# Graph network: one relational layer, then five edge-attention layers on sorted edges

A Trainium2 kernel in raw Bass, and a series of changes to it. Each change is traced through the code, then its result is given.

The kernel first sorts 103125 edges by destination node: it loops over 75 groups of 11 × 125 edges with three rotating buffer slots, and the vector engine builds one-hot masks that the tensor engine multiplies into a histogram in PSUM bank 6. A prefix over that histogram gives each node its first slot, and a second pass over the groups computes every edge's position, to which the gpsimd engine scatters the payload in DRAM. Meanwhile the input is normalised, and a table of relation-specific projections is written block by block by the scalar queue. Afterwards sorted edge data is loaded back, the relational layer gathers table rows, and five attention layers follow. Each engine runs its own instruction stream; counting semaphores order them, and the `Order` helper counts an engine's own steps for dependences within that engine.

## The inputs

The reference program's inputs, by name, type and shape:

~~~text
x: float32 [3125, 64]
src: int32 [103125]
dst: int32 [103125]
edge_attr_16: float32 [103125, 16]
edge_type_8: int32 [103125]
edge_weight1: float32 [103125, 1]
L0_gnn_weight: float32 [8, 64, 64]
L0_gnn_h_bias: float32 [64]
L0_gnn_loop_weight: float32 [64, 64]
L1_gnn_weights: float32 [5, 64, 128]
L1_gnn_biases: float32 [5, 64]
L1_gnn_edge_ws: float32 [5, 128, 16]
L1_gnn_edge_bs: float32 [5, 128]
L1_gnn_atts: float32 [5, 2, 128]
~~~

## The kernel

This version passes the check below. Parts that the changes do not touch are left out, as marked.

~~~python
from contextlib import ExitStack, contextmanager
import concourse.bass as bass
from concourse import mybir
ALU = mybir.AluOpType
ACT = mybir.ActivationFunctionType
AX = mybir.AxisListType.X
F32 = mybir.dt.float32
BF16 = mybir.dt.bfloat16
I32 = mybir.dt.int32
U16 = mybir.dt.uint16
P = 128
N, D = 3125, 64
NB = (N + P - 1) // P
NPAD = NB * P
NFULL = N // P
NREST = N - NFULL * P
E = 103125
R = 8
EF = 16
LAYERS, HEADS = 5, 2
NEG_SLOPE = 0.2
LN_EPS = 1e-5
BIG = 1e30
TE, KE = 125, 11
GE = E // (TE * KE)
BUF3 = 3
assert GE * TE * KE == E and GE % BUF3 == 0
G = 8
NG = 104
NT = NG * G
SL = NT * P
GS = G * P
assert NT >= (E + (P - 1) * NB) // P + 1
TURN = 26
NIT = NG // TURN
assert NIT * TURN == NG
NRB = G
TURNS = 4
W_PAY = EF + 4
UNITS = W_PAY // TURNS
ACC = 100
PER_BANK = 5
BANK = 512
NBANK = NB // PER_BANK
EA1 = EF + 1
LOOP = D + HEADS * EA1
XC = HEADS * D + 2 * HEADS
LB = 8
LH = LB // 2
PER_LAYER = 216
FILL_ROWS = SL // P // 16
SB = (NB + 3) // 4
HB = ((NB + 7) // 8, (NB + 3) // 8)
TC = (NT + P - 1) // P
CHUNKS = [(c, min(P, NT - c * P)) for c in range(TC)]
NODE_BATCHES = [(b, min(4, NB - b)) for b in range(0, NB, 4)]
class Order:
    def __init__(self, eng, sem):
        self.eng, self.sem, self.base, self.n = eng, sem, 0, 0
    def step(self, ins):
        self.n += 1
        ins.then_inc(self.sem, 1)
    def settle(self):
        self.eng.wait_ge(self.sem, self.base + self.n)
    def link(self, ins):
        self.step(ins)
        self.settle()
    @contextmanager
    def loop(self, count, per):
        base, n = self.base, self.n
        with self.eng.Fori(0, count) as i:
            self.base, self.n = base + n + i * per, 0
            yield i
            assert self.n == per, (self.n, per)
        self.base, self.n = base, n + count * per
def build_gnn(nc, x, src, dst, edge_attr_16, edge_type_8, edge_weight1, L0_gnn_weight, L0_gnn_h_bias,
              L0_gnn_loop_weight, L1_gnn_weights, L1_gnn_biases, L1_gnn_edge_ws, L1_gnn_edge_bs, L1_gnn_atts, out):
    def dram(name, shape, dt=F32):
        return nc.dram_tensor(name, shape, dt, kind="Internal").ap()
# ... lines 80 to 89 left out
    with ExitStack() as ctx:
        def sb(name, shape, dt=F32, where=ctx):
            return where.enter_context(nc.sbuf_tensor(name, shape, dt))
        def sem(name):
            return ctx.enter_context(nc.semaphore(name))
        ps = ctx.enter_context(nc.psum_tensor("ps", [P, 8, BANK], F32))
# ... lines 96 to 111 left out
        mean = sb("mean", [P, NB])
        var = sb("var", [P, NB])
        w_ext = sb("w_ext", [D, LAYERS, XC])
        edge_w = sb("edge_w", [HEADS * EA1, LAYERS, D])
        bias_out = sb("bias_out", [P, LAYERS, D])
        att_bias = sb("att_bias", [P, LAYERS, HEADS])
        with ExitStack() as prep:
            rows16 = sb("rows16", [GE, 2, KE * TE], U16, prep)
            edge_c = sb("edge_c", [TE, 6, GE, KE], F32, prep)
            iota16 = sb("iota16", [P, P], BF16, prep)
            edge_parts = sb("edge_parts", [TE, 2, GE, KE], BF16, prep)
            lo_hot = sb("lo_hot", [TE, BUF3, KE, P], BF16, prep)
            hi_hot = sb("hi_hot", [TE, BUF3, KE, NB], BF16, prep)
            payload = sb("payload", [TE, BUF3, KE * W_PAY], F32, prep)
            snap = sb("snap", [P, BUF3, KE + 1, NB], F32, prep)
            picked = sb("picked", [TE, KE, NB], F32, prep)
            base_at = sb("base_at", [TE, KE], F32, prep)
            pos = sb("pos", [TE, BUF3, KE], I32, prep)
            hist = sb("hist", [P, NB], F32, prep)
            before = sb("before", [P, P], F32, prep)
# ... lines 132 to 232 left out
        sj_picked = picked_n[:, 0:LH * G * HEADS * NB].rearrange("p (q u h b) -> p q u h b", q=LH, u=G, h=HEADS)
        tmp_nodes = picked_n[:, 0:NB * D].rearrange("p (b d) -> p b d", d=D)
        scores, running, total = scores_all[:], run_total[:, 0], run_total[:, 1]
        consts_ready = sem("consts_ready")
        dve_steps = sem("dve_steps")
        act_steps = sem("act_steps")
        pe_steps = sem("pe_steps")
        pool_steps = sem("pool_steps")
        prep_over = sem("prep_over")
        slots_tiled = sem("slots_tiled")
        edges_in = sem("edges_in")
        x_in = sem("x_in")
        rows_out = sem("rows_out")
        edge_rows_ready = sem("edge_rows_ready")
        edge_cols_ready = sem("edge_cols_ready")
        edge_turned = sem("edge_turned")
        edge_turn_used = sem("edge_turn_used")
        hist_onehots = sem("hist_onehots")
        hist_used = sem("hist_used")
        hist_read = sem("hist_read")
        prefix_done = sem("prefix_done")
        scat = [sem(f"scat{q}") for q in range(BUF3)]
        rows_in = [sem(f"rows_in{q}") for q in range(BUF3)]
        pos_onehots = sem("pos_onehots")
        pos_masks = sem("pos_masks")
        counts_ready = sem("counts_ready")
        snap_ready = sem("snap_ready")
        looked_up = sem("looked_up")
        pos_ready = sem("pos_ready")
        back_in = [sem(f"back_in{q}") for q in range(2)]
        back_used = sem("back_used")
        ea_out = [sem(f"ea_out{q}") for q in range(2)]
        staged = sem("staged")
        gathered = [sem(f"gathered{j}") for j in range(TURN)]
        sums_ready = sem("sums_ready")
        sums_used = sem("sums_used")
        hT_turned = sem("hT_turned")
        w0_in = sem("w0_in")
        h_ready = sem("h_ready")
        loop_done = sem("loop_done")
        acc_read = sem("acc_read")
        back_packed = sem("back_packed")
        back_turned = sem("back_turned")
        block_ready = sem("block_ready")
        row_cols_ready = sem("row_cols_ready")
        tiles_ready = sem("tiles_ready")
        tiles_iota = sem("tiles_iota")
        proj_done = sem("proj_done")
        tab0_out = sem("tab0_out")
        tab0_staged = sem("tab0_staged")
        off_ready = sem("off_ready")
        var_ready = sem("var_ready")
        std_ready = sem("std_ready")
        w1_in = sem("w1_in")
# ... lines 287 to 351 left out
        def by_tile(line):
            whole = (NT // P) * P * P
            return (line[0:whole].rearrange("(c t e) -> t c e", t=P, e=P),
                    line[whole:SL].rearrange("(t e) -> t e", e=P))
        def bank(b, rows, cols, start=0):
            return ps[0:rows, b, start:start + cols]
        def acc_all(c0, c1):
            return ps[:, 0:NBANK, 0:PER_BANK * ACC].rearrange("p k (b c) -> p k b c", c=ACC)[:, :, :, c0:c1]
        @block.gpsimd
        def _(pool):
# ... lines 362 to 373 left out
            nc.gpsimd.memset(empty_slots[:], 0.0)
            nc.gpsimd.memset(x_res[:, NFULL, :], 0.0).then_inc(consts_ready, 1)
            pool.wait_ge(init_out, 32)
            def arrived(semaphore, value):
                pool.wait_ge(semaphore, value)
                order.settle()
                order.step(nc.gpsimd.tensor_tensor(gate[:], gate[:], gate[:], ALU.add))
            with order.loop(GE // BUF3, BUF3) as i:
                for q in range(BUF3):
                    arrived(pos_ready, i * BUF3 + q + 1)
                    for k in range(KE):
                        pool.indirect_dma_start(
                            slots, bass.IndirectOffsetOnAxis(ap=pos[:, q, k:k + 1], axis=0),
                            payload[:, q, k * W_PAY:(k + 1) * W_PAY], None).then_inc(scat[q], 16)
            pool.wait_ge(prep_over, 1)
            nc.gpsimd.iota(iota_tile[:], [[1, G], [G, NG]], base=0, channel_multiplier=0,
                           allow_small_or_imprecise_dtypes=True).then_inc(tiles_iota, 1)
            def gather(table, ring_rows, it):
                for j in range(TURN):
                    arrived(staged, it * TURN + j + 1)
                    for t in range(j * G, (j + 1) * G):
                        pool.indirect_dma_start(
                            ring_rows[:, t, :], None, table,
                            bass.IndirectOffsetOnAxis(ap=idx_stage[:, t:t + 1], axis=0),
                        ).then_inc(gathered[j], 16)
            pool.wait_ge(tab0_out, 16 * (NB + 1))
            with order.loop(NIT, TURN) as i:
                gather(tab0_rows, ring0, i)
            with order.loop(LAYERS, 2 + NG) as l:
                arrived(fill_ready, l + 1)
                for b in range(NB):
                    pool.indirect_dma_start(
                        fill_dram, bass.IndirectOffsetOnAxis(ap=start_row[:, b:b + 1], axis=0),
                        node_terms[:, b, :], None).then_inc(fill_out, 16)
                arrived(tab1_out, l * 16 + 16)
                with order.loop(NIT, TURN) as i:
                    gather(tab1, ring_rows, (l + 1) * NIT + i)
        @block.sync
        def _(sp):
            sp.dma_start(edge_i[:, 0, :], dst.rearrange("(g k) -> g k", g=GE)).then_inc(edges_in, 16)
            sp.dma_start(edge_i[:, 1, :], src.rearrange("(g k) -> g k", g=GE)).then_inc(edges_in, 16)
            sp.dma_start(edge_i[:, 2, :], edge_type_8.rearrange("(g k) -> g k", g=GE)).then_inc(edges_in, 16)
            sp.dma_start(edge_t[:, 0, :, :].rearrange("g k e -> g (k e)"),
                         edge_weight1.rearrange("(g k) o -> g (k o)", g=GE)).then_inc(edges_in, 16)
            sp.wait_ge(consts_ready, 1)
            sp.dma_start(x_res[:, 0:NFULL, :], nodes_in[0]).then_inc(x_in, 16)
            sp.dma_start(x_res[0:NREST, NFULL, :], nodes_in[1]).then_inc(x_in, 16)
            sp.dma_start(w_types[:].rearrange("i (r o) -> i r o", r=R),
                         L0_gnn_weight.rearrange("r i o -> i r o")).then_inc(w0_in, 16)
# ... lines 423 to 425 left out
            sp.dma_start(slots.rearrange("(p r c) w -> p r (c w)", p=P, c=4),
                         empty_slots[:].rearrange("p c w -> p (c w)").unsqueeze(1)
                         .to_broadcast([P, SL // (4 * P), 4 * W_PAY])).then_inc(init_out, 16)
            sp.dma_start(fill_dram[0:SL].rearrange("(p a r) c -> p a (r c)", p=P, r=FILL_ROWS),
                         empty_fill[:].rearrange("p r c -> p (r c)").unsqueeze(1)
                         .to_broadcast([P, SL // P // FILL_ROWS, FILL_ROWS * 4])).then_inc(init_out, 16)
            sp.wait_ge(edge_rows_ready, 2)
            sp.dma_start(rows_dram.rearrange("g a k -> g (a k)"),
# ... lines 434 to 439 left out
                    sp.wait_ge(payload_free, i * BUF3 + q + 1)
                    sp.dma_start(row_in[:, q, :, :].rearrange("p a k -> p (a k)"),
                                 rows_flat[bass.ds((i * BUF3 + q) * (2 * KE * TE), 2 * KE * TE)]
                                 .partition_broadcast(P)).then_inc(rows_in[q], 16)
                    sp.dma_start(payload[:, q, :].rearrange("e (k w) -> e k w", w=W_PAY)[:, :, 0:EF],
                                 edge_attr_16.rearrange("(g k e) f -> g e k f", k=KE, e=TE)
                                 [bass.ds(i * BUF3 + q, 1)].rearrange("o e k f -> (o e) k f")
                                 ).then_inc(rows_in[q], 16)
            sp.wait_ge(prep_over, 1)
            sp.wait_ge(tab0_out, 16 * (NB + 1))
            with sp.Fori(0, NRB // 2) as i:
                for q in range(2):
                    sp.wait_ge(back_packed, (i * 2 + q + 1) * UNITS)
                    sp.dma_start(back[:, q, :],
                                 slots_by_row[bass.ds(i * 2 + q, 1)].rearrange("o g c -> (o g) c")).then_inc(back_in[q], 16)
            sp.wait_ge(w1_zeroed, 1)
            sp.dma_start(w_ext[:, :, 0:HEADS * D], L1_gnn_weights.rearrange("l i o -> i l o")).then_inc(w1_in, 16)
            sp.dma_start(edge_nat[:], L1_gnn_edge_ws.rearrange("l c f -> c l f")).then_inc(w1_in, 16)
            sp.dma_start(bias_out[:], L1_gnn_biases.rearrange("l c -> (l c)").partition_broadcast(P)).then_inc(w1_in, 16)
            with nc.allow_non_contiguous_dma(reason="small weights, turned"):
                sp.dma_start(edge_bias[:], L1_gnn_edge_bs.rearrange("l c -> c l")).then_inc(w1_in, 16)
                for h in range(HEADS):
                    for side in range(2):
                        sp.dma_start(att[h * D:(h + 1) * D, :, side * HEADS + h],
                                     L1_gnn_atts[:, h, side * D:(side + 1) * D].rearrange("l c -> c l")).then_inc(w1_in, 16)
# ... lines 465 to 467 left out
                    sp.dma_start(edge_w[h * EA1 + EF:(h + 1) * EA1, :, :],
                                 L1_gnn_edge_bs[:, h * D:(h + 1) * D].unsqueeze(0)).then_inc(w1_in, 16)
            sp.wait_ge(edge_att_ready, 1)
            for k in range(G):
                sp.dma_start(edge_att8[k * EF:(k + 1) * EF, k, :], edge_att[:]).then_inc(edge_att8_in, 16)
            sp.wait_ge(keys_ready, 1)
            whole, left = by_tile(lo_dram)
# ... lines 475 to 479 left out
            def load_features(turns, i, j):
                sp.wait_ge(ea_used, turns * TURN + j + 1)
                sp.dma_start(ea_in_sb[:, j % 2, :],
                             ea_dram[:, bass.ds(i * (TURN * G * EF) + j * G * EF, G * EF)]).then_inc(ea_in[j % 2], 16)
            lo_rows = lo_dram.rearrange("(g s) -> g s", g=NG)
            sp.wait_ge(keys_out, 32)
            sp.wait_ge(ea_out[0], 16 * (NRB // 2 + 1))
            sp.wait_ge(ea_out[1], 16 * (NRB // 2 + 1))
            with sp.Fori(0, NIT) as i:
                for j in range(TURN):
# ... lines 490 to 512 left out
            sp.wait_ge(x_done, 1)
            sp.dma_start(out[0:NFULL * P].rearrange("(b p) d -> p b d", p=P), x_res[:, 0:NFULL, :]).then_inc(out_done, 16)
            sp.dma_start(out[NFULL * P:N], x_res[0:NREST, NFULL, :]).then_inc(out_done, 16)
            sp.wait_ge(out_done, 32)
        @block.tensor
        def _(pe):
            order = Order(pe, pe_steps)
            pe.wait_ge(consts_ready, 1)
            pe.wait_ge(edge_cols_ready, 1)
            for k in range(KE):
                if k >= 2:
                    pe.wait_ge(edge_turn_used, k - 1)
                for a in range(6):
                    mm = nc.tensor.transpose(bank(k % 2, TE, GE, a * GE), edge_t[:, a, k, :], ident[0:GE, 0:GE])
                mm.then_inc(edge_turned, 1)
            nc.tensor.matmul(bank(6, P, NB), zeros16[:, 0:P], zeros16[:, 0:NB],
                             start=True, stop=True).then_inc(hist_used, BUF3)
            with pe.Fori(0, GE // BUF3) as i:
                for q in range(BUF3):
                    pe.wait_ge(hist_onehots, i * BUF3 + q + 1)
                    for k in range(KE):
                        mm = nc.tensor.matmul(bank(6, P, NB), lo_hot[:, q, k, :], hi_hot[:, q, k, :],
                                              start=False, stop=True, skip_group_check=True)
                    mm.then_inc(hist_used, 1)
            pe.wait_ge(hist_read, 1)
            nc.tensor.matmul(bank(7, P, NB), before[:], hist[:], start=True, stop=True)
            nc.tensor.matmul(bank(7, P, NB, 32), ones[:], hist[:], start=True, stop=True).then_inc(prefix_done, 1)
            def positions(i):
                for q in range(BUF3):
                    pe.wait_ge(pos_onehots, i * BUF3 + q + 1)
                    nc.tensor.matmul(bank(q, P, (KE + 1) * NB), zeros16[:, 0:P], zeros16[:, 0:(KE + 1) * NB],
                                     start=True, stop=True)
                    for k in range(KE):
                        mm = nc.tensor.matmul(
                            bank(q, P, (KE - k) * NB, (k + 1) * NB).rearrange("p (a b) -> p a b", b=NB),
                            lo_hot[:, q, k, :], hi_hot[:, q, k:k + 1, :].to_broadcast([TE, KE - k, NB]),
                            start=False, stop=True, skip_group_check=True)
                    mm.then_inc(counts_ready, 1)
                    pe.wait_ge(pos_masks, i * BUF3 + q + 1)
                    for k in range(KE):
                        nc.tensor.matmul(bank(3 + q, TE, 1, KE * NB + k), same[:, q, k, :], ones16[0:TE, :],
                                         start=True, stop=True)
                    pe.wait_ge(snap_ready, i * BUF3 + q + 2)
                    for k in range(KE):
                        mm = nc.tensor.matmul(bank(3 + q, TE, NB, k * NB), lo_hotT[:, q, k, :],
                                              snap[:, q, k, :], start=True, stop=True)
                    mm.then_inc(looked_up, 1)
            positions(0)
            pe.wait_ge(w0_in, 48)
            pe.wait_ge(h_ready, 1)
            for n, (b0, nb) in enumerate(NODE_BATCHES):
                if n >= 2:
# ... lines 565 to 575 left out
            def project(b):
                pe.wait_ge(block_ready, b + 1)
                nc.tensor.matmul(bank(7, P, R * D), hT_block[:], w_types[:],
                                 start=True, stop=True).then_inc(proj_done, 1)
            with pe.Fori(0, GE // BUF3 - 1) as i:
                project(i)
                positions(i + 1)
            project(NB - 1)
            def turn_lines(columns, b0, done):
                for c, rows in CHUNKS:
                    mm = nc.tensor.transpose(bank(b0 + c // 4, rows, P, (c % 4) * P), columns[:, c * P:c * P + rows], ident[:])
                mm.then_inc(done, 1)
            def turn_rows(columns, b0, done):
                for u in range(G):
                    mm = nc.tensor.transpose(bank(b0 + u // 4, NG, P, (u % 4) * P), columns[:, u * NG:(u + 1) * NG], ident[:])
                mm.then_inc(done, 1)
            def arrived(semaphore, value, b):
                pe.wait_ge(semaphore, value)
                nc.tensor.matmul(bank(b, P, 1), zeros[:, 0:P], zeros[:, 0:1], start=True, stop=True)
# ... lines 595 to 605 left out
            def zero_acc(waits):
                pe.wait_ge(acc_read, waits)
                for k in range(NBANK):
                    mm = nc.tensor.matmul(bank(k, P, PER_BANK * ACC), zeros[:, 0:P], zeros[:, 0:PER_BANK * ACC],
                                          start=True, stop=True)
                mm.then_inc(sums_used, 2)
            def edge_products(i, j):
                q = j % 2
                pe.wait_ge(ea_in[q], i * (8 * TURN) + (j // 2 + 1) * 16)
                nc.tensor.transpose(bank(5, P, P, q * P), ea_in_sb[:, q, :], ident[:]).then_inc(ea_back_turned, 1)
                arrived(ea_turned_ready, i * TURN + j + 1, 6)
                nc.tensor.matmul(bank(6, P, G * LAYERS * HEADS, q * P), ea_turned[:, q, :],
                                 edge_att8[:].rearrange("p k c -> p (k c)"), start=True, stop=True).then_inc(ce_done, 1)
            def add_up(onehot, sums_in, turn, i):
                for j in range(TURN):
# ... lines 621 to 634 left out
            pe.wait_ge(w1_in, 16 * (4 + 2 * HEADS + HEADS * (LAYERS + 1)))
            pe.wait_ge(back_packed, (NRB + 2) * UNITS)
            for l in range(LAYERS):
                mm = nc.tensor.transpose(bank(5, P, D, l * D), w_ext[:, l, 0:HEADS * D], ident[0:D, 0:D])
# ... lines 639 to 736 left out
        def _(dve):
            order = Order(dve, dve_steps)
            V = nc.vector
# ... lines 740 to 744 left out
            order.link(V.tensor_scalar(before16[:], iota_row[:], iota_col[:, 0:1], None, ALU.is_gt))
            V.memset(empty_slots[:, :, EF + 1:EF + 2], -9999.0).then_inc(empty_ready, 1)
            dve.wait_ge(edges_in, 64)
            order.step(V.tensor_scalar(part_i[:, 0, :], edge_i[:, 0, :], P - 1, None, ALU.bitwise_and))
            order.link(V.tensor_scalar(part_i[:, 1, :], edge_i[:, 0, :], 7, None, ALU.arith_shift_right))
            V.tensor_copy(rows16[:, 0, :], edge_i[:, 0, :]).then_inc(edge_rows_ready, 1)
            V.tensor_copy(rows16[:, 1, :], part_i[:, 0, :]).then_inc(edge_rows_ready, 1)
            V.tensor_copy(edge_t[:, 1:4, :, :].rearrange("g a k e -> g a (k e)"), edge_i[:])
            V.tensor_copy(edge_t[:, 4:6, :, :].rearrange("g a k e -> g a (k e)"), part_i[:]).then_inc(edge_cols_ready, 1)
            def layernorm(x_sums, h_out, centred, n):
                order.link(V.tensor_reduce(mean[:], x_sums[:], AX, ALU.add))
                order.link(V.tensor_scalar(mean[:], mean[:], -1.0 / D, None, ALU.mult))
                order.link(V.tensor_tensor(centred, x_sums[:], mean[:].unsqueeze(2).to_broadcast([P, NB, D]), ALU.add))
                order.link(V.tensor_tensor(h_out[:], centred, centred, ALU.mult))
                order.link(V.tensor_reduce(var[:], h_out[:], AX, ALU.add))
                V.tensor_scalar(var[:], var[:], 1.0 / D, LN_EPS, ALU.mult, ALU.add).then_inc(var_ready, 1)
                dve.wait_ge(std_ready, n)
                order.link(V.reciprocal(var[:], var[:]))
                order.link(V.tensor_tensor(centred, centred, var[:].unsqueeze(2).to_broadcast([P, NB, D]), ALU.mult))
                last = V.tensor_scalar(h_out[:], centred, 0.0, None, ALU.max)
                if n == 1:
                    last.then_inc(h_ready, 1)
                else:
                    order.link(last)
            dve.wait_ge(x_in, 32)
            layernorm(x_res, h_sb, centred0[:], 1)
            for k in range(KE):
                dve.wait_ge(edge_turned, k + 1)
                last = V.tensor_copy(edge_c[:, :, :, k],
                                     bank(k % 2, TE, 6 * GE).rearrange("e (a g) -> e a g", a=6))
                last.then_inc(edge_turn_used, 1)
            dve.wait_ge(edge_turn_used, KE)
            order.step(V.tensor_copy(iota16[:], iota_row[:]))
            order.link(V.tensor_copy(edge_parts[:], edge_c[:, 4:6]))
            def edge_onehots(g, q):
                V.tensor_tensor(lo_hot[:, q, :, :], iota16[0:TE, :].unsqueeze(1).to_broadcast([TE, KE, P]),
                                edge_parts[:, 0, bass.ds(g, 1), :].rearrange("e o k -> e (o k)")
                                .unsqueeze(2).to_broadcast([TE, KE, P]), ALU.is_equal)
                return V.tensor_tensor(hi_hot[:, q, :, :], iota16[0:TE, 0:NB].unsqueeze(1).to_broadcast([TE, KE, NB]),
                                       edge_parts[:, 1, bass.ds(g, 1), :].rearrange("e o k -> e (o k)")
                                       .unsqueeze(2).to_broadcast([TE, KE, NB]), ALU.is_equal)
            with dve.Fori(0, GE // BUF3) as i:
                for q in range(BUF3):
                    dve.wait_ge(hist_used, i * BUF3 + q + 1)
                    edge_onehots(i * BUF3 + q, q).then_inc(hist_onehots, 1)
            dve.wait_ge(hist_used, GE + BUF3)
            V.tensor_copy(hist[:], bank(6, P, NB)).then_inc(hist_read, 1)
            dve.wait_ge(prefix_done, 1)
            order.link(V.tensor_scalar(tiles_f[:], bank(7, P, NB, 32), float(P - 1), None, ALU.add))
            order.link(V.tensor_copy(tiles_i[:], tiles_f[:]))
            order.link(V.tensor_scalar(tiles_i[:], tiles_i[:], 7, None, ALU.arith_shift_right))
            order.link(V.tensor_copy(tiles_f[:], tiles_i[:]))
            order.link(V.tensor_tensor_scan(tiles_cum[:], ones[:, 0:NB], tiles_f[:], 0.0, ALU.mult, ALU.add))
            order.link(V.tensor_tensor(tile0[:], tiles_cum[:], tiles_f[:], ALU.subtract))
            order.link(V.scalar_tensor_tensor(out=first[:], in0=tile0[:], scalar=float(P), in1=bank(7, P, NB),
# ... lines 800 to 805 left out
            def positions(i):
                for q in range(BUF3):
                    g = i * BUF3 + q
                    prev = (q - 1) % BUF3
                    edge_onehots(g, q).then_inc(pos_onehots, 1)
                    dve.wait_ge(rows_in[q], i * 32 + 32)
                    V.tensor_scalar(lo_hotT[:, q, :, :].rearrange("p k e -> p (k e)"), row_in[:, q, 1, :],
                                    iota_col[:, 0:1], None, ALU.is_equal)
                    order.link(V.tensor_tensor(same[:, q, :, :],
                                               row_in[0:TE, q, 0, :].rearrange("p (k e) -> p k e", e=TE),
                                               edge_c[:, 1, bass.ds(g, 1), :].rearrange("e o k -> e (o k)")
                                               .unsqueeze(2).to_broadcast([TE, KE, TE]), ALU.is_equal))
                    V.tensor_tensor(same[:, q, :, :], same[:, q, :, :],
                                    before16[0:TE, 0:TE].unsqueeze(1).to_broadcast([TE, KE, TE]),
                                    ALU.mult).then_inc(pos_masks, 1)
                    V.tensor_copy(payload[:, q, :].rearrange("e (k w) -> e k w", w=W_PAY)[:, :, EF:W_PAY],
                                  edge_c[:, 0:4, bass.ds(g, 1), :].rearrange("e a o k -> e (o k) a"))
                    dve.wait_ge(counts_ready, g + 1)
                    dve.wait_ge(snap_ready, g + 1)
                    V.tensor_tensor(snap[:, q, :, :], bank(q, P, (KE + 1) * NB).rearrange("p (k b) -> p k b", b=NB),
                                    snap[:, prev, KE:KE + 1, :].to_broadcast([P, KE + 1, NB]),
                                    ALU.add).then_inc(snap_ready, 1)
                    dve.wait_ge(looked_up, g + 1)
                    order.link(V.tensor_tensor(picked[:], bank(3 + q, TE, KE * NB).rearrange("e (k b) -> e k b", b=NB),
                                               hi_hot[:, q, :, :], ALU.mult))
                    order.link(V.tensor_reduce(base_at[:], picked[:], AX, ALU.add))
                    V.tensor_tensor(pos[:, q, :], base_at[:], bank(3 + q, TE, KE, KE * NB),
                                    ALU.add).then_inc(pos_ready, 1)
            positions(0)
            for n, (b0, nb) in enumerate(NODE_BATCHES):
                dve.wait_ge(hT_turned, n + 1)
                V.tensor_copy(hT[:, b0 * P:(b0 + nb) * P], bank(6 + n % 2, D, nb * P)).then_inc(hT_ready[n % 2], 1)
            dve.wait_ge(loop_done, 1)
            V.tensor_tensor(x_res[:].rearrange("p b d -> p (b d)"), x_res[:].rearrange("p b d -> p (b d)"),
                            ps[:].rearrange("p k c -> p (k c)")[:, 0:NB * D], ALU.add).then_inc(acc_read, 1)
            dve.wait_ge(w0_in, 48)
            V.memset(gate2[:], 0.0).then_inc(tab0_out, 16)
            dve.wait_ge(tab0_out, 16)
            V.tensor_copy(hT_block[:], hT[:, 0:P]).then_inc(block_ready, 1)
            def add_bias(b):
                dve.wait_ge(proj_done, b + 1)
                dve.wait_ge(tab0_out, b * 16 + 16)
                V.tensor_tensor(tab0_sb[:].rearrange("p (r d) -> p r d", d=D),
                                bank(7, P, R * D).rearrange("p (r d) -> p r d", d=D),
                                bias_types[:].unsqueeze(1).to_broadcast([P, R, D]), ALU.add).then_inc(tab0_staged, 1)
            with order.loop(GE // BUF3 - 1, 3 * BUF3) as i:
                positions(i + 1)
                add_bias(i)
                V.tensor_scalar(hT_block[:], hT[:, bass.ds((i + 1) * P, P)], 0.0, None, ALU.add).then_inc(block_ready, 1)
            add_bias(NB - 1)
            for q in range(BUF3):
                dve.wait_ge(scat[q], GE // BUF3 * 16 * KE)
            order.link(V.memset(gate2[:], 0.0))
            V.memset(gate2[:], 0.0).then_inc(prep_over, 1)
            dve.wait_ge(prep_over, 1)
            V.memset(edge_att8[:], 0.0)
            V.memset(att[:], 0.0).then_inc(w1_zeroed, 1)
            V.memset(ea_pack[:, :, 0:1], 0.0).then_inc(back_packed, 2 * UNITS)
            for q in range(2):
                V.memset(gate2[:], 0.0).then_inc(ea_out[q], 16)
                dve.wait_ge(ea_out[q], 16)
            with dve.Fori(0, NRB // 2) as i:
                for q in range(2):
                    for k in range(UNITS):
                        u = i * 2 + q
                        dve.wait_ge(back_turned, u * UNITS + k + 1)
                        turned = bank(k, P, TURNS * NG).rearrange("p (w g) -> p w g", g=NG)
                        if k == 0:
                            dve.wait_ge(ea_out[q], i * 16 + 16)
                        if k < EF // TURNS:
                            features = ea_pack[:, q, :].rearrange("p (g f) -> p f g", f=EF)
                            V.tensor_scalar(features[:, k * TURNS:(k + 1) * TURNS, :], turned, 0.0, None,
                                            ALU.add).then_inc(back_packed, 1)
                        else:
                            V.tensor_scalar(pay[:, :, bass.ds(u * NG, NG)], turned, 0.0, None, ALU.add).then_inc(back_packed, 1)
            dve.wait_ge(back_packed, (NRB + 2) * UNITS)
            order.step(V.scalar_tensor_tensor(out=idx0_f[:], in0=pay[:, 2, :], scalar=float(R), in1=pay[:, 3, :],
                                              op0=ALU.mult, op1=ALU.add))
# ... lines 884 to 907 left out
            V.tensor_copy(att_bias[:].rearrange("p l h -> p (l h)"), bank(6, P, LAYERS * HEADS, 64))
            V.tensor_copy(edge_att[:], bank(6, EF, LAYERS * HEADS, 32)).then_inc(edge_att_ready, 1)
            order.step(V.memset(keys[:], -1.0))
            order.link(V.tensor_scalar(hi_i[:], idx[:, 0:NT], 7, None, ALU.arith_shift_right))
# ... lines 912 to 932 left out
            for k, flags in enumerate((head_run[:, GS - 1:GS], tail_run[:, 0:1])):
                V.tensor_copy(carry_col[0:NG, 0:4], flags.to_broadcast([NG, 4])).then_inc(flags_cols, 1)
                dve.wait_ge(flags_turned, k + 1)
                order.link(V.tensor_copy(row_flags[0:4, 2 * k, :], bank(7, 4, P, k * P)))
# ... lines 937 to 941 left out
            with dve.Fori(0, NIT) as i:
                for j in range(TURN):
# ... lines 944 to 958 left out
                    V.tensor_scalar(ce_sb[:, :, bass.ds(t0, G)],
                                    bank(6, P, G * LAYERS * HEADS, q * P).rearrange("p (u c) -> p c u", u=G),
                                    0.0, None, ALU.add).then_inc(ea_used, 1)
                    r = j * G
                    dve.wait_ge(gathered[j], i * (16 * G) + 16 * G)
# ... lines 964 to 990 left out
            def spread_back(values, spread, r, l):
                for h in range(HEADS):
                    order.step(V.tensor_tensor_scan(spread[:, h, ::-1], keep_back_neg[:, ::-1], values[:, h, ::-1], -BIG,
                                                    ALU.add, ALU.max))
                order.settle()
                carry(spread[:, :, 0], HEADS, 2, True, -BIG, r, l)
                for h in range(HEADS):
                    order.step(V.scalar_tensor_tensor(out=spread[:, h, :], in0=tail_neg[:], scalar=carry_in[0:NG, h:h + 1],
                                                      in1=spread[:, h, :], op0=ALU.add, op1=ALU.max))
                order.settle()
            with order.loop(LAYERS, PER_LAYER) as l:
                V.tensor_scalar(h_sb[:], h_sb[:], 0.0, None, ALU.max).then_inc(h_ready, 1)
                for n, (b0, nb) in enumerate(NODE_BATCHES):
                    if n % 2 == 0:
# ... lines 1005 to 1012 left out
                V.scalar_tensor_tensor(out=node_terms[:, :, HEADS:], in0=loop_w[:], scalar=NEG_SLOPE,
                                       in1=loop_w[:], op0=ALU.mult, op1=ALU.max).then_inc(fill_ready, 1)
                at_src_t = at_src.rearrange("p b h -> p h b")
                order.link(V.tensor_copy(s_src3[:, 0, :, :], at_src_t))
# ... lines 1017 to 1021 left out
                with order.loop(NG // LB, 4) as i:
                    for half in range(2):
                        for q in range(half * LH, half * LH + LH):
# ... lines 1025 to 1027 left out
                            V.tensor_tensor(
                                sj_picked[:, q % LH, :, :, :],
                                bank(4 + q % LH, P, G * HEADS * NB).rearrange("p (u h b) -> p u h b", u=G, h=HEADS),
                                hi_hot_n[:, q, :].rearrange("p (u b) -> p u b", u=G).unsqueeze(2)
                                .to_broadcast([P, G, HEADS, NB]), ALU.mult).then_inc(sj_read, 1)
                        dve.wait_ge(sj_read, l * NG + i * LB + half * LH + LH + LB)
                        order.link(V.tensor_reduce(sj_part[:].rearrange("p h t -> p t h"),
# ... lines 1035 to 1092 left out
                with order.loop(NIT, TURN) as i:
                    for j in range(TURN):
# ... lines 1095 to 1111 left out
                        V.tensor_tensor(edge_sums[:, :, :, 0:EF],
                                        ea_in_sb[:, q, :].rearrange("p (t f) -> p t f", t=G).unsqueeze(2)
                                        .to_broadcast([P, G, HEADS, EF]),
                                        w.unsqueeze(3).to_broadcast([P, G, HEADS, EF]), ALU.mult).then_inc(ea_used, 1)
                        V.tensor_tensor(edge_sums[:, :, :, EF], w, w_loop_t, ALU.add)
                        V.tensor_scalar(sums_in[:, q, :, LOOP:ACC], w_loop_t, 0.0, None, ALU.add)
# ... lines 1118 to 1136 left out
                order.link(V.scalar_tensor_tensor(out=h_sb[:], in0=tmp_nodes, scalar=1.0 / HEADS,
                                                  in1=bias_out[:, bass.ds(l, 1), :].to_broadcast([P, NB, D]),
                                                  op0=ALU.mult, op1=ALU.add))
            V.tensor_tensor(x_res[:], x_res[:], h_sb[:], ALU.add).then_inc(x_done, 1)
        @block.scalar
        def _(act):
# ... lines 1143 to 1146 left out
            def free_payload(i, q):
                act.wait_ge(payload_free, i * BUF3 + q + BUF3)
                act.wait_ge(scat[q], i * (16 * KE) + 16 * KE)
                nc.scalar.copy(gate_act[:, 1:2], gate_act[:, 0:1]).then_inc(payload_free, 1)
            def store_table(b):
                act.wait_ge(tab0_staged, b + 1)
                act.dma_start(tab0_blocks[bass.ds(b, 1)].rearrange("o p c -> (o p) c"), tab0_sb[:]).then_inc(tab0_out, 16)
            act.wait_ge(var_ready, 1)
            nc.scalar.activation(var[:], var[:], ACT.Sqrt).then_inc(std_ready, 1)
            for q in range(BUF3):
                free_payload(0, q)
            with act.Fori(0, GE // BUF3 - 1) as i:
                free_payload(i + 1, 0)
                free_payload(i + 1, 1)
                store_table(i)
                free_payload(i + 1, 2)
            store_table(NB - 1)
            with act.Fori(0, NRB // 2) as i:
                for q in range(2):
                    act.wait_ge(back_packed, (i * 2 + q + 3) * UNITS)
                    act.dma_start(ea_dram[:, bass.ds((i * 2 + q) * (NG * EF), NG * EF)], ea_pack[:, q, :]).then_inc(ea_out[q], 16)
            with act.Fori(0, NIT) as i:
                for j in range(TURN):
                    act.wait_ge(hots_made, i * TURN + j + 3)
                    act.dma_start(lohot_dram[bass.ds(i * TURN + j, 1)].rearrange("o p s -> (o p) s"),
                                  lo_hot0[:, j % 2, :]).then_inc(hots_out[j % 2], 16)
                    act.dma_start(hihot_dram[bass.ds(i * TURN + j, 1)].rearrange("o p s -> (o p) s"),
                                  hi_hot0[:, j % 2, :]).then_inc(hots_out[j % 2], 16)
            act.wait_ge(ce_filled, 1)
            act.dma_start(ce_dram.rearrange("l p c -> p l c"),
                          ce_sb.rearrange("p (l h) t -> p l (h t)", h=HEADS)).then_inc(ce_out, 16)
            act.wait_ge(var_ready, 2)
            nc.scalar.activation(var[:], var[:], ACT.Sqrt).then_inc(std_ready, 1)
            def arrived(semaphore, value):
                act.wait_ge(semaphore, value)
                order.settle()
                order.step(nc.scalar.copy(gate_act[:, 1:2], gate_act[:, 0:1]))
# ... lines 1184 to 1214 left out
_OUTS = [((N, D), "float32")]
_INS = ["x", "src", "dst", "edge_attr_16", "edge_type_8", "edge_weight1", "L0_gnn_weight", "L0_gnn_h_bias",
        "L0_gnn_loop_weight", "L1_gnn_weights", "L1_gnn_biases", "L1_gnn_edge_ws", "L1_gnn_edge_bs", "L1_gnn_atts"]
def kernel(**inputs):
# ... lines 1219 to 1224 left out
    for name in _INS:
        a = _np.ascontiguousarray(inputs[name])
        arrays[f"in_{name}_dram"] = a
        args.append(nc.dram_tensor(f"in_{name}_dram", a.shape, _mybir.dt.from_np(a.dtype), kind="ExternalInput").ap())
    for i, (shape, dtype) in enumerate(_OUTS):
        dt = _mybir.dt.from_np(_np.dtype(dtype))
        args.append(nc.dram_tensor(f"out_{i}_dram", shape, dt, kind="ExternalOutput").ap())
# ... lines 1232 to 1235 left out
~~~

## The check

Each version is built for the chip and then run in the instruction-level simulator with its race detector on. The run must end, and the outputs must be finite and agree with the reference within bounds. A version can fail by a data race (a PSUM bank conflict among them), a semaphore race, a deadlock, NaN or inf, wrong values, a read of memory that it has not written, or a refusal by the build. The simulator fills memory that was never written with NaN and refuses most reads of bytes that still belong to an earlier tile.

## Change 1, to the kernel above

~~~diff
--- before.py
+++ after.py
@@ -787,7 +787,7 @@
                 for q in range(BUF3):
                     dve.wait_ge(hist_used, i * BUF3 + q + 1)
                     edge_onehots(i * BUF3 + q, q).then_inc(hist_onehots, 1)
-            dve.wait_ge(hist_used, GE + BUF3)
+            dve.wait_ge(hist_used, GE + 1)
             V.tensor_copy(hist[:], bank(6, P, NB)).then_inc(hist_read, 1)
             dve.wait_ge(prefix_done, 1)
             order.link(V.tensor_scalar(tiles_f[:], bank(7, P, NB, 32), float(P - 1), None, ALU.add))
~~~

The change lowers the value of `hist_used` for which the vector engine waits, before it copies `bank(6, P, NB)` into `hist`, from `GE + BUF3` to `GE + 1`. Two things are to be checked: whether `hist_used` at `GE + 1` implies that the last group's matmuls into bank 6 have completed, and whether the histogram matmuls have finished reading `lo_hot` and `hi_hot` before `positions(0)` rewrites them.

The zeroing matmul raises `hist_used` by `BUF3` = 3, and the last matmul of each of the `GE` = 75 groups raises it by 1, so the full count is 78. The new target is 76 = 3 + 73, a value that group 72, counted from 0, already brings. The matmuls of groups 73 and 74 write `bank(6, P, NB)` after waiting only for `hist_onehots`, which the vector engine raises ahead of the copy.

Nothing therefore orders `V.tensor_copy(hist[:], bank(6, P, NB))` against group 73's matmuls from slot 1, on the same 128 partitions. The Trainium skill's page "PSUM — Partial Sum Buffer" counts such a pair as a collision that can return wrong data, and the counts of two groups can be missing from `hist`.

`positions(0)` stands behind `dve.wait_ge(prefix_done, 1)`. A matmul issued after the whole histogram loop raises `prefix_done`, and that page has matmuls complete in program order, so `lo_hot` and `hi_hot` are free. The race is at bank 6.

Verdict: it fails with a data race.

Result: the version failed with a data race.

~~~text
PsumBankConflict: PSUM bank conflict (core 0): PE WRITE(ps) and the earlier DVE READ(ps) both use PSUM bank 6, partitions 0-31, and nothing orders them: the earlier instruction is DVE instruction #185 and engine PE is only synchronized with DVE instructions through #182. Two engines may not access one 2048-byte PSUM bank within the same 32-partition quadrant at the same time, reads included and whether or not their bytes overlap (here partitions 0-127 on DVE and 0-127 on PE): the bank is one single-ported RAM per partition and the hardware does not arbitrate. On trn2 the NEFF runs to completion and NRT reports TRAINIUM_NC_ERROR_TYPE_PSUM_COLLISION (NRT_EXEC_COMPLETED_WITH_ERR, code 1004), a colliding read can return corrupted data and a colliding Activation or DVE write is mostly dropped; measured for every pairing of a PE write, an Activation read or write and a DVE read or write in one block, clean across quadrants and across banks. Order the two with a semaphore wait, or put them on different banks. (neuron-cc's scheduler fences such pairs, in a pass concourse does not run; Tile serializes the accesses to each PSUM bank.)
[cut]
~~~

## Change 2, to the kernel above

~~~diff
--- before.py
+++ after.py
@@ -526,7 +526,7 @@
                     mm = nc.tensor.transpose(bank(k % 2, TE, GE, a * GE), edge_t[:, a, k, :], ident[0:GE, 0:GE])
                 mm.then_inc(edge_turned, 1)
             nc.tensor.matmul(bank(6, P, NB), zeros16[:, 0:P], zeros16[:, 0:NB],
-                             start=True, stop=True).then_inc(hist_used, BUF3)
+                             start=True, stop=True).then_inc(hist_used, 1)
             with pe.Fori(0, GE // BUF3) as i:
                 for q in range(BUF3):
                     pe.wait_ge(hist_onehots, i * BUF3 + q + 1)
@@ -787,7 +787,7 @@
                 for q in range(BUF3):
                     dve.wait_ge(hist_used, i * BUF3 + q + 1)
                     edge_onehots(i * BUF3 + q, q).then_inc(hist_onehots, 1)
-            dve.wait_ge(hist_used, GE + BUF3)
+            dve.wait_ge(hist_used, GE + 1)
             V.tensor_copy(hist[:], bank(6, P, NB)).then_inc(hist_read, 1)
             dve.wait_ge(prefix_done, 1)
             order.link(V.tensor_scalar(tiles_f[:], bank(7, P, NB, 32), float(P - 1), None, ALU.add))
~~~

The change makes the zeroing matmul on bank 6 raise `hist_used` by 1 instead of `BUF3`, and lowers the final wait before the copy into `hist` to `GE + 1`. Two things are to be checked: whether each `hist_used` wait in the one-hot loop can be met by matmuls of earlier groups alone, and whether `GE + 1` is reached only after the last group's matmuls into bank 6.

Ahead of group g's one-hots stands `dve.wait_ge(hist_used, i * BUF3 + q + 1)`, that is g + 1. The zeroing matmul now gives 1, so the wait is met once groups 0 to g - 1 have each given theirs. Group 0 needs the zeroing matmul alone, which follows waits on `consts_ready`, `edge_cols_ready` and `edge_turn_used` up to 9, all raised ahead of this loop. Group g's matmuls wait for `hist_onehots` at g + 1, which the one-hots of group g bring. Each engine waits only for earlier work of the other, so no circle forms, and group g - 3, the last reader of slot q, is among the finished groups.

The increments sum to 1 + 75 = 76, which equals `GE + 1`, and only group 74's last matmul brings the 76th. The Trainium skill's page "TensorE: Matmul & The Clock Gate" has matmuls complete in program order, so all 75 × 11 have written bank 6 by then. The tensor engine's next instructions stand behind `pe.wait_ge(hist_read, 1)`, so the copy has bank 6 to itself.

Verdict: it passes the check.

Result: the version passed the check.

## Change 3, to the kernel above

~~~diff
--- before.py
+++ after.py
@@ -774,14 +774,12 @@
                                      bank(k % 2, TE, 6 * GE).rearrange("e (a g) -> e a g", a=6))
                 last.then_inc(edge_turn_used, 1)
             dve.wait_ge(edge_turn_used, KE)
-            order.step(V.tensor_copy(iota16[:], iota_row[:]))
-            order.link(V.tensor_copy(edge_parts[:], edge_c[:, 4:6]))
             def edge_onehots(g, q):
-                V.tensor_tensor(lo_hot[:, q, :, :], iota16[0:TE, :].unsqueeze(1).to_broadcast([TE, KE, P]),
-                                edge_parts[:, 0, bass.ds(g, 1), :].rearrange("e o k -> e (o k)")
+                V.tensor_tensor(lo_hot[:, q, :, :], iota_row[0:TE, :].unsqueeze(1).to_broadcast([TE, KE, P]),
+                                edge_c[:, 4, bass.ds(g, 1), :].rearrange("e o k -> e (o k)")
                                 .unsqueeze(2).to_broadcast([TE, KE, P]), ALU.is_equal)
-                return V.tensor_tensor(hi_hot[:, q, :, :], iota16[0:TE, 0:NB].unsqueeze(1).to_broadcast([TE, KE, NB]),
-                                       edge_parts[:, 1, bass.ds(g, 1), :].rearrange("e o k -> e (o k)")
+                return V.tensor_tensor(hi_hot[:, q, :, :], iota_row[0:TE, 0:NB].unsqueeze(1).to_broadcast([TE, KE, NB]),
+                                       edge_c[:, 5, bass.ds(g, 1), :].rearrange("e o k -> e (o k)")
                                        .unsqueeze(2).to_broadcast([TE, KE, NB]), ALU.is_equal)
             with dve.Fori(0, GE // BUF3) as i:
                 for q in range(BUF3):
~~~

The change drops the copies into `iota16` and `edge_parts`, with their step and link, and lets `edge_onehots` compare `iota_row` with `edge_c` directly. Two things are to be checked: whether `iota_row` and planes 4 and 5 of `edge_c` are complete and visible before the first `edge_onehots`, and whether nothing left in the kernel reads `iota16` or `edge_parts` or counts on the two removed `dve_steps` increments.

The vector queue already reads `iota_row` in `order.link(V.tensor_scalar(before16[:], iota_row[:], iota_col[:, 0:1], None, ALU.is_gt))`, well ahead of `edge_onehots`. Each of the `KE` = 11 copies into `edge_c[:, :, :, k]` raises `edge_turn_used` by 1, and `dve.wait_ge(edge_turn_used, KE)` stays, so planes 4 and 5 are complete and visible. They hold `dst & 127` and `dst >> 7`, at most 127 and 24. These are exact in fp32 as in bf16, so `ALU.is_equal` writes the same 0 or 1.

The two comparisons in `edge_onehots` were the printed readers of `iota16` and `edge_parts`; both now name `iota_row` and `edge_c`. In `Order`, `step` adds 1 to `self.n` together with one increment, and `settle` waits for `self.base + self.n`. Dropping one step and one link therefore takes two increments away and lowers every later target by two. The pair stood outside `order.loop`, so no `per` changes. The links in `layernorm` had settled all earlier steps, so no needed wait goes.

Verdict: it passes the check.

Result: the version passed the check.

## Change 4, on top of change 3

~~~diff
--- before.py
+++ after.py
@@ -452,6 +452,11 @@
                     sp.wait_ge(back_packed, (i * 2 + q + 1) * UNITS)
                     sp.dma_start(back[:, q, :],
                                  slots_by_row[bass.ds(i * 2 + q, 1)].rearrange("o g c -> (o g) c")).then_inc(back_in[q], 16)
+                    if q == 1:
+                        for p in range(2):
+                            sp.wait_ge(back_packed, (i * 2 + p + 3) * UNITS)
+                            sp.dma_start(ea_dram[:, bass.ds((i * 2 + p) * (NG * EF), NG * EF)],
+                                         ea_pack[:, p, :]).then_inc(ea_out[p], 16)
             sp.wait_ge(w1_zeroed, 1)
             sp.dma_start(w_ext[:, :, 0:HEADS * D], L1_gnn_weights.rearrange("l i o -> i l o")).then_inc(w1_in, 16)
             sp.dma_start(edge_nat[:], L1_gnn_edge_ws.rearrange("l c f -> c l f")).then_inc(w1_in, 16)
@@ -785,7 +790,7 @@
                 for q in range(BUF3):
                     dve.wait_ge(hist_used, i * BUF3 + q + 1)
                     edge_onehots(i * BUF3 + q, q).then_inc(hist_onehots, 1)
-            dve.wait_ge(hist_used, GE + BUF3)
+            dve.wait_ge(hist_used, GE + 1)
             V.tensor_copy(hist[:], bank(6, P, NB)).then_inc(hist_read, 1)
             dve.wait_ge(prefix_done, 1)
             order.link(V.tensor_scalar(tiles_f[:], bank(7, P, NB, 32), float(P - 1), None, ALU.add))
@@ -830,6 +835,23 @@
                     V.tensor_tensor(pos[:, q, :], base_at[:], bank(3 + q, TE, KE, KE * NB),
                                     ALU.add).then_inc(pos_ready, 1)
             positions(0)
+            def layernorm(x_sums, h_out, centred, n):
+                order.link(V.tensor_reduce(mean[:], x_sums[:], AX, ALU.add))
+                order.link(V.tensor_scalar(mean[:], mean[:], -1.0 / D, None, ALU.mult))
+                order.link(V.tensor_tensor(centred, x_sums[:], mean[:].unsqueeze(2).to_broadcast([P, NB, D]), ALU.add))
+                order.link(V.tensor_tensor(h_out[:], centred, centred, ALU.mult))
+                order.link(V.tensor_reduce(var[:], h_out[:], AX, ALU.add))
+                V.tensor_scalar(var[:], var[:], 1.0 / D, LN_EPS, ALU.mult, ALU.add).then_inc(var_ready, 1)
+                dve.wait_ge(std_ready, n)
+                order.link(V.reciprocal(var[:], var[:]))
+                order.link(V.tensor_tensor(centred, centred, var[:].unsqueeze(2).to_broadcast([P, NB, D]), ALU.mult))
+                last = V.tensor_scalar(h_out[:], centred, 0.0, None, ALU.max)
+                if n == 1:
+                    last.then_inc(h_ready, 1)
+                else:
+                    order.link(last)
+            dve.wait_ge(x_in, 32)
+            layernorm(x_res, h_sb, centred0[:], 1)
             for n, (b0, nb) in enumerate(NODE_BATCHES):
                 dve.wait_ge(hT_turned, n + 1)
                 V.tensor_copy(hT[:, b0 * P:(b0 + nb) * P], bank(6 + n % 2, D, nb * P)).then_inc(hT_ready[n % 2], 1)
@@ -1159,10 +1181,6 @@
                 store_table(i)
                 free_payload(i + 1, 2)
             store_table(NB - 1)
-            with act.Fori(0, NRB // 2) as i:
-                for q in range(2):
-                    act.wait_ge(back_packed, (i * 2 + q + 3) * UNITS)
-                    act.dma_start(ea_dram[:, bass.ds((i * 2 + q) * (NG * EF), NG * EF)], ea_pack[:, q, :]).then_inc(ea_out[q], 16)
             with act.Fori(0, NIT) as i:
                 for j in range(TURN):
                     act.wait_ge(hots_made, i * TURN + j + 3)
~~~

The change moves the `ea_dram` stores from the scalar queue into the sync engine's `back` loop, lowers the final `hist_used` wait to `GE + 1`, and adds a `layernorm` definition and call after `positions(0)`. Two things are to be checked: whether `hist_used` at `GE + 1` covers every matmul into bank 6, and whether each wait on `std_ready` and `h_ready` is met by the `layernorm` pass whose `var` and `h_sb` it guards.

The zeroing matmul still raises `hist_used` by `BUF3` = 3, as in the version it starts from, so 75 groups bring the count to 78. The vector engine now goes on at `GE + 1` = 76 = 3 + 73. Groups 73 and 74 remain: 2 × 11 matmuls into `bank(6, P, NB)` that wait only for `hist_onehots`, raised ahead of the copy. `V.tensor_copy(hist[:], bank(6, P, NB))` reads that bank on the same partitions with no order against group 73, which the Trainium skill's page "PSUM — Partial Sum Buffer" names a collision.

The second `layernorm(x_res, h_sb, centred0[:], 1)` waits for `std_ready` at 1, which the first pass's `ACT.Sqrt` has given. Its `V.reciprocal` thus takes a `var` without a square root, whose write nothing settles. `pe.wait_ge(h_ready, 1)` is also met by the first pass while the second rewrites `h_sb`.

That second fault lies behind `positions(0)`, and the copy into `hist` precedes `positions(0)` on the vector queue, so bank 6 is met first.

Verdict: it fails with a data race.

Result: the version failed with a data race.

~~~text
PsumBankConflict: PSUM bank conflict (core 0): PE WRITE(ps) and the earlier DVE READ(ps) both use PSUM bank 6, partitions 0-31, and nothing orders them: the earlier instruction is DVE instruction #183 and engine PE is only synchronized with DVE instructions through #180. Two engines may not access one 2048-byte PSUM bank within the same 32-partition quadrant at the same time, reads included and whether or not their bytes overlap (here partitions 0-127 on DVE and 0-127 on PE): the bank is one single-ported RAM per partition and the hardware does not arbitrate. On trn2 the NEFF runs to completion and NRT reports TRAINIUM_NC_ERROR_TYPE_PSUM_COLLISION (NRT_EXEC_COMPLETED_WITH_ERR, code 1004), a colliding read can return corrupted data and a colliding Activation or DVE write is mostly dropped; measured for every pairing of a PE write, an Activation read or write and a DVE read or write in one block, clean across quadrants and across banks. Order the two with a semaphore wait, or put them on different banks. (neuron-cc's scheduler fences such pairs, in a pass concourse does not run; Tile serializes the accesses to each PSUM bank.)
[cut]
~~~
